# A change to a kernel

A Trainium2 kernel in Tile. Each change is traced through the code before it is run; then its result is given, and at the end why.

## The inputs

The reference program's inputs, by name, type and shape:

~~~text
L0_attn_x: float32 [1, 2048, 512]
L0_attn_ln1_g: float32 [512]
L0_attn_ln1_b: float32 [512]
L0_attn_ln2_g: float32 [512]
L0_attn_ln2_b: float32 [512]
L0_attn_tm_decay: float32 [512]
L0_attn_tm_first: float32 [512]
L0_attn_tm_mk: float32 [1, 1, 512]
L0_attn_tm_mv: float32 [1, 1, 512]
L0_attn_tm_mr: float32 [1, 1, 512]
L0_attn_Wk: float32 [512, 512]
L0_attn_Wv: float32 [512, 512]
L0_attn_Wr: float32 [512, 512]
L0_attn_Wo: float32 [512, 512]
L0_attn_cm_mk: float32 [1, 1, 512]
L0_attn_cm_mr: float32 [1, 1, 512]
L0_attn_Wkey: float32 [2048, 512]
L0_attn_Wval: float32 [512, 2048]
L0_attn_Wcr: float32 [512, 512]
L0_ffn_w_gate_up: float32 [4096, 512]
L0_ffn_w_down: float32 [512, 2048]
~~~

## The kernel

This version passes the check below.

~~~python
from collections import deque
from contextlib import ExitStack
import concourse.bass as bass
import concourse.tile as tile
from concourse import mybir
from concourse._compat import with_exitstack
from concourse.masks import make_identity
F32 = mybir.dt.float32
AF = mybir.ActivationFunctionType
ALU = mybir.AluOpType
I32 = mybir.dt.int32
SYNC = mybir.DependencyInfo(mybir.DependencyClass.Sync, mybir.DependencyReason.SCHED_ONLY)
P = 128
H = 512
NC = H // P
TB = 512
NT = TB // P
HB = TB // 2
EPS = 1e-5
PLAIN = 2
WAIT = 5
STEP = 1.72
SHARE = 0.88
WARM = 44
PP0 = -1e38
LN1G, LN1B, LN2G, LN2B, FIRST, MK, MV, MR, CK, CR = range(10)
NVEC = 10
WK, WV, WR, WO, WCR = range(5)
WKEY = 5
WVAL = 9
WG = 13
WU = 17
NW = 21
A11, A12, A22, A21, S1, S2, S3, S4 = range(8)
B11, B12, B21, B22, T1, T2, T4 = range(7)
T3 = B12
@with_exitstack
def rwkv_ffn_kernel(
    ctx: ExitStack,
    tc: tile.TileContext,
    x: bass.AP,
    vecs: bass.AP,
    w: bass.AP,
    wd: bass.AP,
    out: bass.AP,
):
    nc = tc.nc
    ntok = x.shape[0]
    NB = ntok // TB
    x_t = x.rearrange("(b t p) h -> b p t h", t=NT, p=P)
    out_t = out.rearrange("(b t p) h -> b p t h", t=NT, p=P)
    const = ctx.enter_context(tc.tile_pool(name="const", bufs=1))
    wring = ctx.enter_context(tc.tile_pool(name="wring", bufs=12))
    tokp = ctx.enter_context(tc.tile_pool(name="tokp", bufs=5))
    opp = ctx.enter_context(tc.tile_pool(name="opp", bufs=3))
    up = ctx.enter_context(tc.tile_pool(name="up", bufs=6))
    small = ctx.enter_context(tc.tile_pool(name="small", bufs=3))
    ps = ctx.enter_context(tc.tile_pool(name="ps", bufs=8, space=bass.MemoryType.PSUM))
    dram = ctx.enter_context(tc.tile_pool(name="dram", bufs=1, space=bass.MemoryType.DRAM))
    mixes = ctx.enter_context(ExitStack())
    htp = mixes.enter_context(tc.tile_pool(name="htp", bufs=2))
    prep = mixes.enter_context(tc.tile_pool(name="prep", bufs=6))
    pools = {"q": mixes.enter_context(tc.tile_pool(name="qp", bufs=30))}
    def q_tile(name):
        return pools["q"].tile([P, 2, HB], F32, tag="q", name=name)
    def u_tile(name):
        return up.tile([P, 2, HB], F32, tag="u", name=name)
    def tok_tile(name):
        return tokp.tile([P, NT, H], F32, tag="tok", name=name)
    def bank():
        return ps.tile([P, 2, HB], F32, tag="ps", name="ps")
    def scratch(name, n):
        return [
            dram.tile([P, 2 * HB], F32, tag=f"{name}_{k}", name=f"{name}_{k}") for k in range(n)
        ]
    def flat(t):
        return t.rearrange("p a b -> p (a b)")
    def parts(n):
        return [flat(w[n, k]) for k in range(4)]
    sums, sources = {}, {}
    for n in range(NW):
        sources[n], sums[n] = parts(n), scratch(f"sum{n}", 4)
    for k in range(4):
        sources["d", k] = [wd[q, k] for q in range(4)]
        sums["d", k] = scratch(f"d{k}", 4)
    for q in (A11, A12, A22, S1, S2, S3, S4):
        sources["dd", q] = [wd[q, k] if q < 4 else sums["d", k][q - 4] for k in range(4)]
        sums["dd", q] = scratch(f"dd{q}", 4)
    latest = []
    def paced(load):
        if latest:
            tc.add_manual_dep(load.ins, latest[0], SYNC, reason="pace")
    def raw_quarters(n, eng):
        raw = []
        for k in range(4):
            t = wring.tile([P, 2, HB], F32, tag="w", name="w")
            eng.dma_start(t, w[n, k])
            raw.append(t)
        return raw
    def prepare(n, own):
        raw = []
        for k in range(4):
            t = prep.tile([P, 2, HB], F32, tag="raw", name="raw") if own else q_tile("q")
            paced(nc.gpsimd.dma_start(flat(t), sources[n][k]))
            raw.append(t)
        yield 1
        a11, a12, a22, a21 = raw
        for k, o, i0, i1, op in (
            (0, a22, a21, a22, ALU.add),
            (2, a21, a11, a21, ALU.subtract),
            (1, a11, a22, a11, ALU.subtract),
            (3, a12, a12, a11, ALU.subtract),
        ):
            tt(o, i0, i1, op)
            nc.gpsimd.dma_start(sums[n][k], flat(o))
            yield
    def ring(src):
        t = wring.tile([P, 2, HB], F32, tag="w", name="w")
        nc.sync.dma_start(flat(t), src)
        return t
    def weight(n, q):
        if q >= 4:
            need_sums(n)
            return ring(sums[n][q - 4])
        return ring(sources[n][q])
    def down_weight(q, k):
        if k >= 4:
            need_sums(("dd", q))
            src = sums["dd", q][k - 4]
        elif q >= 4:
            need_sums(("d", k))
            src = sums["d", k][q - 4]
        else:
            src = wd[q, k]
        return ring(src).rearrange("p a (h c) -> p (a h) c", c=P)
    def load_x(b, queues=None):
        t = tok_tile("x")
        for k in range(NT):
            eng = queues[k] if queues else nc.sync
            paced(eng.dma_start(t[:, k, :], x_t[b][:, k, :]))
        return t
    spent = [0.0]
    slack = [0.0]
    put_off = deque()
    hot = deque()
    background = deque()
    def cost(n, fixed=0.135, per=0.00107):
        spent[0] += max(0.17, fixed + per * n)
    def later(fn, ticks=1):
        put_off.append([ticks - 1, fn])
    def flush_one():
        put_off.popleft()[1]()
    def flush():
        while put_off:
            flush_one()
    def step(item, wait):
        try:
            r = next(item[1])
        except StopIteration:
            item[4].remove(item)
            finished.add(item[2])
            return True
        return True if wait or r is None else None
    def run_one(wait):
        blocked = False
        for item in list(hot)[:1] + list(background)[:3]:
            ready = item[0]
            if ready is not None and not item[3]:
                if blocked or not ready():
                    blocked = True
                    continue
                item[3] = True
            if step(item, wait):
                return True
        assert not wait
        return False
    finished = set()
    preps = deque()
    credit = [0.0, 0.0]
    def prep_one():
        item = preps[0]
        if item[1] > 0:
            return False
        try:
            if next(item[2]) is not None:
                item[1] = WAIT
        except StopIteration:
            preps.popleft()
            finished.add(("sums", item[0]))
            if len(preps) > 1 and item[3] > 1:
                begin(preps[1])
            elif preps:
                begin(preps[0])
        return True
    def begin(item):
        if not item[4]:
            item[4] = True
            next(item[2])
            item[1] = WAIT
    def prepare_all(ns, own, depth):
        empty = not preps
        for n in ns:
            preps.append([n, 0, prepare(n, own), depth, False])
        if empty:
            for item in list(preps)[:depth]:
                begin(item)
    def need_sums(n):
        while ("sums", n) not in finished:
            begin(preps[0])
            preps[0][1] = 0
            prep_one()
    def due():
        for item in put_off:
            item[0] -= 1
        while put_off and put_off[0][0] < 0:
            put_off.popleft()[1]()
    def tick(length=STEP):
        for item in preps:
            item[1] -= 1
        slack[0] = max(min(slack[0] + SHARE * length - spent[0], 2.5), -2.5)
        spent[0] = 0.0
        credit[0] = min(credit[0] + credit[1], 2.0)
        while slack[0] > 0 and (hot or background or preps):
            go = False
            if preps and credit[0] >= 1 and prep_one():
                credit[0] -= 1
                go = True
            elif hot or background:
                go = run_one(False)
            slack[0] -= spent[0]
            spent[0] = 0.0
            if not go:
                break
    def push(name, gen, ready=None):
        background.append([ready, gen, name, False, background])
    def urgent(name, gen):
        hot.append([None, gen, name, False, hot])
    def need(name):
        while name not in finished:
            run_one(True)
        slack[0] = min(slack[0], 0.0)
        spent[0] = 0.0
    xin = {0: load_x(0, (nc.sync, nc.scalar, nc.sync, nc.scalar))}
    vec = const.tile([P, NVEC, NC], F32, name="vec")
    nc.scalar.dma_start(vec, vecs)
    first = {WK: raw_quarters(WK, nc.sync)}
    first[WR] = raw_quarters(WR, nc.scalar)
    first[WV] = raw_quarters(WV, nc.sync)
    ident = const.tile([P, P], F32, name="ident")
    make_identity(nc, ident)
    warm = const.tile([P, 1], F32, name="warm")
    nc.vector.memset(warm, 0.0)
    nc.scalar.activation(warm, warm, AF.Exp)
    pt = ps.tile([P, 2, HB], F32, tag="ps", name="warm")
    for _ in range(WARM):
        nc.tensor.transpose(pt[:, 0, 0:P], ident, ident)
    onem = const.tile([P, 5, NC], F32, name="onem")
    nfirst = const.tile([P, NC], F32, name="nfirst")
    def constants():
        nc.vector.tensor_scalar(onem, vec[:, MK : CR + 1, :], -1.0, 1.0, ALU.mult, ALU.add)
        nc.vector.tensor_scalar(nfirst, vec[:, FIRST, :], -1.0, PP0, ALU.mult, ALU.add)
    carry = {}
    for s in "ab":
        carry[s] = const.tile([P, NC, 1], F32, name=f"carry_{s}")
        nc.vector.memset(carry[s], 0.0)
    def vcol(row, c):
        return vec[:, row, c : c + 1]
    def size(ap):
        n = 1
        for d in ap.shape[1:]:
            n *= d
        return n
    def tt(out, a, b, op):
        nc.vector.tensor_tensor(out, a, b, op)
        cost(size(out))
    def ts(out, *args):
        nc.vector.tensor_scalar(out, *args)
        cost(size(out), 0.1, 0.00085)
    def stt(out, *args):
        nc.vector.scalar_tensor_tensor(out, *args)
        cost(size(out))
    def moments(src, mv):
        for t in range(src.shape[1]):
            st = small.tile([P, 6], F32, tag="st", name="st")
            nc.vector.bn_stats(st, src[:, t, :])
            nc.vector.bn_aggr(mv[:, t, :], st)
            cost(512)
            cost(0)
            yield
    def rsqrt(v, y, n):
        a = small.tile([P, n], F32, tag=f"a{n}", name="a")
        yi = y.bitcast(I32)
        ts(yi, v.bitcast(I32), 1, None, ALU.logical_shift_right)
        ts(yi, yi, -1.0, float(0x5F3759DF), ALU.mult, ALU.add)
        yield
        for _ in range(3):
            stt(a, y, -0.5, y, ALU.mult, ALU.mult)
            tt(a, a, v, ALU.mult)
            stt(y, a, 1.5, y, ALU.add, ALU.mult)
            yield
    def scaled(src, dst, mv, rstd):
        for t in range(NT):
            ts(
                dst[:, t, :],
                src[:, t, :],
                mv[:, t, 0:1],
                rstd[:, t : t + 1],
                ALU.subtract,
                ALU.mult,
            )
            yield
    def transposed(h, evacuate):
        for c in range(NC):
            pt = bank()
            flat = pt.rearrange("p a b -> p (a b)")
            for t in range(NT):
                nc.tensor.transpose(
                    flat[:, t * P : (t + 1) * P], h[:, t, c * P : (c + 1) * P], ident
                )
            evacuate(c, flat)
            spent[0] += 0.4
            yield
    def shifted_norm(s, h, hT, g, b):
        nc.vector.tensor_copy(hT[:, :, 0:1], carry[s])
        cost(0)
        def evacuate(c, pt):
            nc.scalar.activation(
                hT[:, c, 1:], pt, AF.Identity, bias=vcol(b, c), scale=vcol(g, c)
            )
        yield from transposed(h, evacuate)
        yield 1
        nc.vector.tensor_copy(carry[s], hT[:, :, TB : TB + 1])
        cost(0)
    def sums_of(B):
        for o, i0, i1 in (T1, B12, B11), (T2, B22, T1), (T4, B21, T2), (T3, B22, B12):
            tt(B[o], B[i0], B[i1], ALU.subtract)
            yield
    live_ops = [0]
    def op_free():
        return live_ops[0] < 3
    def op_tile(name):
        assert op_free(), name
        live_ops[0] += 1
        m = opp.tile([P, 7, 2, HB], F32, tag="op", name=name)
        return m, {k: m[:, k] for k in range(7)}
    def op_done():
        live_ops[0] -= 1
    def mix(key, hT, row, plain=False):
        m, B = op_tile("mix")
        B["key"] = key
        ops[key] = B
        def dst(c):
            k = c // 2
            return m[:, 2 * k : 2 * k + 2, c % 2, :]
        def shifted(c):
            nc.scalar.activation(
                dst(c),
                hT[:, c, 0:TB].rearrange("p (j t) -> p j t", j=2),
                AF.Copy,
                scale=onem[:, row - MK, c : c + 1],
            )
        def mixed(c):
            stt(
                dst(c),
                hT[:, c, 1:].rearrange("p (j t) -> p j t", j=2),
                vcol(row, c),
                dst(c),
                ALU.mult,
                ALU.add,
            )
        shifted(0)
        shifted(1)
        yield 1
        for c in range(NC):
            mixed(c)
            if c + 2 < NC:
                shifted(c + 2)
            yield
        finished.add(B["key"])
        if not plain:
            yield from sums_of(B)
    held = []
    def release():
        while held:
            pop_held()
    def pop_held():
        if held:
            length, step = held.pop(0)
            step()
            tick(length)
    def unit(weights, Bs, sink, by_token, done=None, free=None, loose=False):
        acc, tmp = {}, {}
        last = len(weights) - 1
        def product(z, a, b, first, between=None):
            if first:
                acc[z] = bank()
            pz = acc[z]
            wt = [weight(n, a) for n in weights]
            for g, wg in enumerate(wt):
                act = Bs[g][b]
                for m in range(2):
                    for k in range(2):
                        lo = slice(m * P, (m + 1) * P)
                        lhsT = act[:, k, lo] if by_token else wg[:, k, lo]
                        rhs = wg[:, k, :] if by_token else act[:, k, :]
                        mm = nc.tensor.matmul(
                            pz[:, m, :],
                            lhsT=lhsT,
                            rhs=rhs,
                            start=first and g == 0 and m == 0 and k == 0,
                            stop=g == last and k == 1,
                            skip_group_check=True,
                        )
                latest[:] = [mm.ins.name]
                due()
                if g < last:
                    tick()
                    if between is not None and g > 0:
                        between()
        def snapshot(name):
            tmp[name] = u_tile(name)
            nc.scalar.copy(tmp[name], acc["z"])
        def add(z, name):
            tt(tmp[name], acc[z], tmp[name], ALU.add)
        def step1():
            product("z", A11, B11, True, pop_held)
            snapshot("s1")
        def step2():
            product("v", A12, B21, True)
            add("v", "s1")
            sink(0, 0, tmp["s1"])
        def step3():
            product("z", S2, T2, False)
            snapshot("u2")
        def step4():
            product("x", S4, B22, True)
        def step5():
            product("z", S1, T1, False)
            snapshot("u4")
            def rest():
                add("x", "u4b")
                sink(0, 1, tmp["u4b"])
            def both():
                tt(tmp["u2"], tmp["u2"], tmp["u4"], ALU.subtract)
                if loose:
                    tmp["u4c"] = u_tile("u4c")
                    nc.vector.tensor_copy(tmp["u4c"], tmp["u4"])
                    cost(2 * HB)
                tmp["u4b"] = tmp["u4"]
                rest()
            later(both, 1)
        def step6():
            if loose:
                product("y", S3, T3, True)
                add("y", "u4c")
                sink(1, 1, tmp["u4c"])
                return
            product("z", S3, T3, False)
            sink(1, 1, acc["z"])
        def step7():
            if loose:
                tt(tmp["u2"], tmp["u2"], tmp["u4c"], ALU.add)
            product("z", A22, T4, loose)
            add("z", "u2")
            sink(1, 0, tmp["u2"])
            if free is not None:
                free()
            if done is not None:
                later(done, 2)
        order = (step1, step2, None, step3, step4, None, step5)
        if last > 0:
            order = (step1, step4, step3, step2, step5)
        for s in order:
            if s is None:
                pop_held()
            else:
                s()
                tick()
        held.extend(((STEP, step6), (STEP, step7)))
        if loose:
            release()
            flush()
    def plain_unit(n, B, sink, by_token, done=None, free=None, halfway=None):
        wq = first.pop(n, None) or raw_quarters(n, nc.sync)
        acc = {}
        quads = [(i, j) for i in range(2) for j in range(2)]
        if halfway:
            order = [(kc, [(i, j)]) for j in range(2) for kc in range(NC) for i in range(2)]
        else:
            order = [(kc, [q]) for q in quads for kc in range(NC)]
        for at, (kc, qs) in enumerate(order):
            kb, k = divmod(kc, 2)
            if halfway and at == 2 * NC - 2:
                halfway()
            for i, j in qs:
                if kc == 0:
                    acc[i, j] = bank()
                act = B[(B11, B12, B21, B22)[2 * kb + j]]
                wg = wq[(A11, A12, A21, A22)[2 * i + kb]]
                for m in range(2):
                    lo = slice(m * P, (m + 1) * P)
                    mm = nc.tensor.matmul(
                        acc[i, j][:, m, :],
                        lhsT=act[:, k, lo] if by_token else wg[:, k, lo],
                        rhs=wg[:, k, :] if by_token else act[:, k, :],
                        start=kc == 0 and m == 0,
                        stop=kc == NC - 1,
                        skip_group_check=True,
                    )
                latest[:] = [mm.ins.name]
                if kc % 2 == 1:
                    due()
                if kc == NC - 1:
                    sink(i, j, acc[i, j])
                if kc % 2 == 1:
                    tick()
        if free is not None:
            free()
        if done is not None:
            later(done, 2)
    class Lazy:
        def __init__(self, key, plain=False):
            self.key = key
            self.sums = () if plain else (T1, T2, T3, T4)
        def __getitem__(self, b):
            while self.key not in ops:
                assert put_off, self.key
                flush()
            if b in self.sums:
                while (*self.key, "t") not in finished:
                    run_one(True)
            return ops[self.key][b]
    def product_of(b, n, name, sink, by_token, done=None, free=op_done):
        if (b, name) not in ops:
            flush()
        plain = b < PLAIN and n <= WO
        B = Lazy((b, name), plain)
        if name != "g":
            need((b, name))
        if plain:
            plain_unit(
                n, B, sink, by_token, done, free, second_half if (b, name) == (0, "k") else None
            )
        else:
            unit([n], [B], sink, by_token, done, free)
    x1s, ops, hTs = {}, {}, {}
    def residual(b, xb, cols):
        x1 = tok_tile("x1")
        x1s[b] = x1
        for t, (mean, scale) in enumerate(cols):
            shift = small.tile([P, 1], F32, tag="shift", name="shift")
            stt(shift, mean, -1.0, scale, ALU.mult, ALU.mult)
            nc.scalar.activation(x1[:, t, :], xb[:, t, :], AF.Identity, bias=shift, scale=scale)
            spent[0] += 0.4
            yield
    def affine(var, mv):
        n = mv.shape[1]
        ts(var[:, :n], mv[:, :, 1], EPS, None, ALU.add)
        ts(var[:, n : 2 * n], mv[:, :, 1], 1.0 + EPS, EPS * EPS, ALU.mult, ALU.add)
    def time_norm(b):
        xb = xin.pop(b)
        mv = small.tile([P, NT, 2], F32, tag="mv", name="mv")
        yield from moments(xb, mv)
        var = small.tile([P, 2 * NT], F32, tag="var2", name="var2")
        affine(var, mv)
        two = small.tile([P, 2 * NT], F32, tag="two", name="two")
        yield from rsqrt(var, two, 2 * NT)
        rstd, both = two[:, :NT], two[:, NT:]
        h = tok_tile("h")
        yield from scaled(xb, h, mv, both)
        hT = htp.tile([P, NC, TB + 1], F32, tag="hT", name="hT_a")
        hTs[b, "a"] = hT
        tails[b] = residual(b, xb, [(mv[:, t, 0:1], rstd[:, t : t + 1]) for t in range(NT)])
        yield 1
        yield from shifted_norm("a", h, hT, LN1G, LN1B)
    def first_block():
        xb = xin.pop(0)
        hT = htp.tile([P, NC, TB + 1], F32, tag="hT", name="hT_a")
        hTs[0, "a"] = hT
        h = tok_tile("h")
        m, B = op_tile("mix")
        ops[0, "k"] = B
        finished.add((0, "k"))
        mhalf = const.tile([P, 4], F32, name="mhalf")
        nc.vector.memset(mhalf, -0.5)
        cols = []
        def normed(j):
            mv = small.tile([P, 2, 2], F32, tag="mv", name="mv")
            yield from moments(xb[:, 2 * j : 2 * j + 2, :], mv)
            var = small.tile([P, 4], F32, tag="var2", name="var2")
            affine(var, mv)
            two = small.tile([P, 4], F32, tag="two", name="two")
            nc.gpsimd.tensor_tensor(two, var, mhalf, ALU.pow)
            yield
            for t in range(2):
                cols.append((mv[:, t, 0:1], two[:, t : t + 1]))
                ts(
                    h[:, 2 * j + t, :],
                    xb[:, 2 * j + t, :],
                    mv[:, t, 0:1],
                    two[:, 2 + t : 3 + t],
                    ALU.subtract,
                    ALU.mult,
                )
                yield
        def mixed(j, other):
            at = slice(j * HB, (j + 1) * HB)
            by_one = slice(j * HB + 1, (j + 1) * HB + 1)
            for c in range(NC):
                pt = bank()
                for t in range(2):
                    nc.tensor.transpose(
                        pt[:, 0, t * P : (t + 1) * P],
                        h[:, 2 * j + t, c * P : (c + 1) * P],
                        ident,
                    )
                nc.scalar.activation(
                    hT[:, c, by_one],
                    pt[:, 0, :],
                    AF.Identity,
                    bias=vcol(LN1B, c),
                    scale=vcol(LN1G, c),
                )
                d = m[:, 2 * (c // 2) + j, c % 2, :]
                nc.scalar.activation(d, hT[:, c, at], AF.Copy, scale=onem[:, 0, c : c + 1])
                stt(d, hT[:, c, by_one], vcol(MK, c), d, ALU.mult, ALU.add)
                next(other, None)
        one, two = normed(0), normed(1)
        for _ in range(3):
            next(one)
        next(two)
        for _ in one:
            pass
        constants()
        nc.vector.tensor_copy(hT[:, :, 0:1], carry["a"])
        next(two)
        next(two)
        mixed(0, two)
        for _ in two:
            pass
        def second():
            mixed(1, iter(()))
            tails[0] = residual(0, xb, cols)
            nc.vector.tensor_copy(carry["a"], hT[:, :, TB : TB + 1])
            finished.add("norm0")
            slack[0] = spent[0] = 0.0
        return second
    tails = {}
    def push_residual(b):
        def run():
            yield from tails.pop(b)
        push(("x1", b), run(), lambda: f"norm{b}" in finished)
    def time_mix(b, name):
        row = {"k": MK, "r": MR, "v": MV}[name]
        yield from mix((b, name), hTs[b, "a"], row, b < PLAIN)
    def push_mix(b, name, gen):
        norm = f"normb{b}" if name in ("cr", "ck") else f"norm{b}"
        push((b, name, "t"), gen, lambda: norm in finished and op_free())
    qs = {}
    def k_unit(b):
        q = qs[b] = {}
        def sink(i, j, c):
            r = q_tile("r")
            for o in range(2):
                n = 2 * i + o
                nc.scalar.activation(
                    r[:, o, :], c[:, o, :], AF.Relu, bias=nfirst[:, n : n + 1], scale=-1.0
                )
            e = q_tile("e")
            q[i, j] = e
            nc.scalar.activation(e, r, AF.Exp, scale=-1.0)
            nc.scalar.activation(r, r, AF.Exp)
            later(lambda: stt(e, e, 0.5, r, ALU.mult, ALU.mult), 2)
        product_of(b, WK, "k", sink, False)
    def r_unit(b):
        q = qs[b]
        def sink(i, j, c):
            sg = q_tile("sg")
            nc.scalar.activation(sg, c, AF.Tanh, scale=0.5)
            later(lambda: stt(q[i, j], sg, 1.0, q[i, j], ALU.add, ALU.mult), 1)
        product_of(b, WR, "r", sink, False)
    def hidden_sums(key, q, plain=False):
        B = {B11: q[0, 0], B12: q[0, 1], B21: q[1, 0], B22: q[1, 1]}
        ops[key] = B
        if not plain:
            for t in (T1, T2, T4):
                B[t] = q_tile("t")
            urgent((*key, "t"), sums_of(B))
    def v_unit(b):
        q = qs[b]
        def sink(i, j, c):
            tt(q[i, j], c, q[i, j], ALU.mult)
        def done():
            hidden_sums((b, "g"), q, b < PLAIN)
        product_of(b, WV, "v", sink, False, done)
    def block_view(t, i, j):
        return t[:, 2 * j : 2 * j + 2, i * HB : (i + 1) * HB]
    def out_unit(b):
        need(("x1", b))
        def sink(i, j, c):
            v = block_view(x1s[b], i, j)
            tt(v, c, v, ALU.add)
        product_of(b, WO, "g", sink, True, free=None)
    gates = {}
    def channel_norm(b):
        x1 = x1s[b]
        mv = small.tile([P, NT, 2], F32, tag="mv", name="mv")
        yield from moments(x1, mv)
        var = small.tile([P, NT], F32, tag="var", name="var")
        ts(var, mv[:, :, 1], EPS, None, ALU.add)
        rstd = small.tile([P, NT], F32, tag="rstd", name="rstd")
        yield from rsqrt(var, rstd, NT)
        h = tok_tile("h")
        yield from scaled(x1, h, mv, rstd)
        hT = htp.tile([P, NC, TB + 1], F32, tag="hT", name="hT_b")
        hTs[b, "b"] = hT
        yield 1
        yield from shifted_norm("b", h, hT, LN2G, LN2B)
    def channel_mix(b, name):
        yield from mix((b, name), hTs[b, "b"], {"cr": CR, "ck": CK}[name])
    def gate_unit(b):
        def sink(i, j, c):
            s = q_tile("sr")
            nc.scalar.activation(s, c, AF.Tanh, scale=0.5)
            gates[b, i, j] = s
        product_of(b, WCR, "cr", sink, True)
    def up_unit(b, g):
        s = {}
        def sink(i, j, c):
            t = q_tile("s")
            nc.scalar.activation(t, c, AF.Silu)
            s[i, j] = t
        unit(
            [WKEY + g],
            [Lazy((b, "ck"))],
            sink,
            False,
            lambda: hidden_sums((b, g), s),
            op_done if g == 3 else None,
        )
    resid = [dram.tile([P, NT, H], F32, tag=f"res{b}", name=f"res{b}") for b in range(NB)]
    def down_unit(b):
        def sink(i, j, c):
            s = gates.pop((b, i, j))
            stt(s, s, 1.0, c, ALU.add, ALU.mult)
            v = block_view(x1s[b], i, j)
            stt(v, s, 0.5, v, ALU.mult, ALU.add)
        def done():
            nc.sync.dma_start(resid[b], x1s.pop(b))
        unit(
            [WVAL + g for g in range(4)],
            [Lazy((b, g)) for g in range(4)],
            sink,
            True,
            done,
            loose=b == NB - 1,
        )
    rs = {}
    loads = {}
    def load_resid(b):
        r = tok_tile("resid")
        paced(nc.sync.dma_start(r, resid[b]))
        loads[b] = r, load_x(b)
    def ffn_in(b):
        r, xr = loads.pop(b)
        for t in range(NT):
            tt(r[:, t, :], r[:, t, :], xr[:, t, :], ALU.add)
            yield
        rs[b] = r
        mv = small.tile([P, NT, 2], F32, tag="mv", name="mv")
        yield from moments(r, mv)
        var = small.tile([P, NT], F32, tag="var", name="var")
        ts(var, mv[:, :, 1], EPS, None, ALU.add)
        rstd = small.tile([P, NT], F32, tag="rstd", name="rstd")
        yield from rsqrt(var, rstd, NT)
        z = tok_tile("z")
        yield from scaled(r, z, mv, rstd)
        m, B = op_tile("zT")
        ops[b, "z"] = B
        yield 1
        def evacuate(c, pt):
            k = c // 2
            nc.scalar.copy(
                m[:, 2 * k : 2 * k + 2, c % 2, :], pt.rearrange("p (j t) -> p j t", j=2)
            )
        yield from transposed(z, evacuate)
        finished.add((b, "z"))
        yield 1
        yield from sums_of(B)
    gated = {}
    def ffn_gate(b, g):
        s = gated[b, g] = {}
        def sink(i, j, c):
            t = q_tile("s")
            nc.scalar.activation(t, c, AF.Silu)
            s[i, j] = t
        unit([WG + g], [Lazy((b, "z"))], sink, False)
    def ffn_up(b, g):
        s = gated.pop((b, g))
        hid = hidden.setdefault(b, {})
        def sink(i, j, c):
            q = (B11, B12, B21, B22)[2 * i + j]
            if q not in hid:
                hid[q] = hidden_tile()
            tt(hid[q][:, g], c, s[i, j], ALU.mult)
            if g == 3:
                made.add((b, q))
                if q in (B11, B22):
                    quarter_sums(b, 0 if q == B11 else 1)
        def done():
            if g == 0:
                for t in (T1, T2, T4):
                    hid[t] = hidden_tile()
            urgent((b, "f", g), sums_of({t: hid[t][:, g] for t in hid}))
            if g == 3:
                made.update((b, t) for t in (T1, T2, T4, "T3"))
        unit([WU + g], [Lazy((b, "z"))], sink, False, done, op_done if g == 3 else None)
    hidden, made, asked = {}, set(), set()
    room = {}
    DOWN = ((A11, B11), (S4, B22), (S2, T2), (A12, B21), (S1, T1), (S3, T3), (A22, T4))
    def hidden_tile():
        return room["hidden"].tile([P, 4, 2, HB], F32, tag="hid", name="hid")
    def last_room():
        room["hidden"] = ctx.enter_context(tc.tile_pool(name="hidden", bufs=7))
        pools["q"] = ctx.enter_context(tc.tile_pool(name="fq", bufs=15))
        more = ctx.enter_context(tc.tile_pool(name="more", bufs=1))
        m, _ = op_tile("quads")
        tiles = [m[:, k] for k in range(7)]
        tiles.append(more.tile([P, 2, HB], F32, name="quad"))
        tiles = [t.rearrange("p a (h c) -> p (a h) c", c=P) for t in tiles]
        room["sets"] = tiles[:4], tiles[4:]
    def quarters(t):
        return {2 * k + m: t[:, :, k, m * P : (m + 1) * P] for k in range(2) for m in range(2)}
    def quarter_operand(b, n):
        x = quarters(hidden[b][DOWN[n][1]])
        new = room["sets"][n % 2]
        x[T1], x[T2], x[T4] = new[:3]
        x["T3"] = new[3] if n < 2 else x[B12]
        return x
    def quarter_sums(b, n):
        x = quarter_operand(b, n)
        asked.add((b, n))
        def run():
            for o, i0, i1 in (T1, B12, B11), (T2, B22, T1), (T4, B21, T2), ("T3", B22, B12):
                tt(x[o], x[i0], x[i1], ALU.subtract)
                yield
        urgent((b, "quarters", n), run())
    def down_product(b, sink, final):
        base = {}
        def summed(n, r):
            def add(o, i, j=None):
                tt(base[o], base[i], r if j is None else base[j], ALU.add)
            if n == 0:
                base["p1"] = r
            elif n == 1:
                base["p3"] = r
            elif n == 2:
                base["u2"] = r
                add("u2", "u2", "p1")
            elif n == 3:
                add("p1", "p1")
                sink(0, 0, base["p1"])
            elif n == 4:
                base["u4"] = r
                add("u4", "u4", "u2")
                add("p3", "p3", "u4")
                sink(0, 1, base["p3"])
            elif n == 5:
                add("u4", "u4")
                sink(1, 1, base["u4"])
                add("u2", "u2")
                if final:
                    sink(1, 0, base["u2"])
            elif final:
                sink(1, 0, r, True)
            else:
                add("u2", "u2")
                sink(1, 0, base["u2"])
        def steps(n):
            a, t = DOWN[n]
            st = {}
            x = quarter_operand(b, n)
            def product(dst, q, k, first):
                if k in (T1, T2, T4, "T3"):
                    while (b, n) not in asked:
                        flush_one()
                    while (b, "quarters", n) not in finished:
                        run_one(True)
                wt = down_weight(a, q)
                for g in range(4):
                    mm = nc.tensor.matmul(
                        dst,
                        lhsT=x[k][:, g, :],
                        rhs=wt[:, g, :],
                        start=first and g == 0,
                        stop=g == 3,
                        skip_group_check=True,
                    )
                latest[:] = [mm.ins.name]
                due()
            def keep(n, m):
                nc.scalar.copy(st["r"][:, m, n * P : (n + 1) * P], st["z"])
            def first():
                st["r"] = u_tile("r")
                st["z"] = flat(bank())[:, :P]
                product(st["z"], A11, B11, True)
                keep(0, 0)
            def second():
                st["y"] = flat(bank())[:, : 2 * P].rearrange("p (m c) -> p m c", m=2)
                product(st["y"][:, 0, :], A12, B21, True)
            def third():
                product(st["z"], S2, T2, False)
                keep(1, 0)
            def fourth():
                product(st["y"][:, 1, :], S4, B22, True)
            def fifth():
                product(st["z"], S1, T1, False)
                keep(0, 1)
                def rest():
                    r = st["r"]
                    tt(r[:, 0, P:], r[:, 0, P:], r[:, 1, :P], ALU.subtract)
                    tt(r[:, :, :P], st["y"], r[:, :, :P], ALU.add)
                later(rest, 1)
            def sixth():
                product(st["z"], S3, "T3", False)
                keep(1, 1)
            def seventh():
                product(st["z"], A22, T4, False)
                r = st["r"]
                tt(r[:, 0, P:], st["z"], r[:, 0, P:], ALU.add)
                if n + 2 < 7:
                    quarter_sums(b, n + 2)
                summed(n, r)
            return first, second, third, fourth, fifth, sixth, seventh
        half = STEP / 2
        for n in range(7):
            t = DOWN[n][1]
            while (b, t if t != T3 else "T3") not in made:
                flush_one()
            one = steps(n)
            one[0]()
            tick(half)
            pop_held()
            one[1]()
            tick(half)
            pop_held()
            for k in range(2, 5):
                one[k]()
                tick(half)
            held.extend((half, k) for k in one[5:])
    def ffn_down(b):
        final = b == NB - 1
        def sink(i, j, c, last=False):
            v = block_view(rs[b], i, j)
            tt(v, c, v, ALU.add)
            if final and (i, j) == (1, 0) and not last:
                return
            eng = nc.sync if final else nc.gpsimd
            eng.dma_start(
                out_t[b][:, 2 * j : 2 * j + 2, i * HB : (i + 1) * HB],
                rs[b][:, 2 * j : 2 * j + 2, i * HB : (i + 1) * HB],
            )
        down_product(b, sink, final)
    early = [WCR] + [WKEY + g for g in range(4)] + [WVAL + g for g in range(4)]
    late = [n + g for g in range(4) for n in (WG, WU)] + [("dd", A11)]
    late += [("d", k) for k in range(4)] + [("dd", q) for q in (S4, S2, A12, S1, S3, A22)]
    ctx.enter_context(
        tc.manual_schedule(
            engines={mybir.EngineType.PE, mybir.EngineType.DVE, mybir.EngineType.Activation}
        )
    )
    second_half = first_block()
    for n in "rv":
        push_mix(0, n, time_mix(0, n))
    push_residual(0)
    credit[1] = 0.5
    k_unit(0)
    prepare_all(early, False, 2)
    xin[1] = load_x(1)
    push("norm1", time_norm(1))
    for n in "krv":
        push_mix(1, n, time_mix(1, n))
    push_residual(1)
    r_unit(0)
    v_unit(0)
    k_unit(1)
    out_unit(0)
    push("normb0", channel_norm(0))
    push_mix(0, "cr", channel_mix(0, "cr"))
    push_mix(0, "ck", channel_mix(0, "ck"))
    r_unit(1)
    v_unit(1)
    prepare_all([WK, WR, WV, WO] + late, True, 1)
    for b in range(NB):
        nxt = b + 2 < NB
        if nxt:
            xin[b + 2] = load_x(b + 2)
        if b == NB - 1:
            load_resid(0)
        gate_unit(b)
        if b + 1 < NB:
            out_unit(b + 1)
        need((b, "ck"))
        if nxt:
            push(f"norm{b + 2}", time_norm(b + 2))
        for g in range(4):
            up_unit(b, g)
            if b == 1 and g == 0:
                credit[1] = 0.55
            if g == 0:
                if nxt:
                    push_mix(b + 2, "k", time_mix(b + 2, "k"))
                    push_residual(b + 2)
                    push_mix(b + 2, "r", time_mix(b + 2, "r"))
                if b + 1 < NB:
                    push(f"normb{b + 1}", channel_norm(b + 1))
                if nxt:
                    push_mix(b + 2, "v", time_mix(b + 2, "v"))
                if b + 1 < NB:
                    push_mix(b + 1, "cr", channel_mix(b + 1, "cr"))
                    push_mix(b + 1, "ck", channel_mix(b + 1, "ck"))
        if b == NB - 1:
            push((0, "z", "t"), ffn_in(0), op_free)
        down_unit(b)
        if nxt:
            for n, u in (("k", k_unit), ("r", r_unit), ("v", v_unit)):
                u(b + 2)
    while preps:
        need_sums(preps[-1][0])
    mixes.close()
    last_room()
    for b in range(NB):
        for g in range(4):
            if b == 0 or g > 0:
                need((b, "z"))
                ffn_gate(b, g)
            if g == 0 and b + 1 < NB:
                load_resid(b + 1)
            ffn_up(b, g)
            if g == 1 and b + 1 < NB:
                push((b + 1, "z", "t"), ffn_in(b + 1), op_free)
        if b + 1 < NB:
            need((b + 1, "z"))
            ffn_gate(b + 1, 0)
        ffn_down(b)
    release()
    flush()
def _layout(inputs):
    import numpy as np
    def get(name):
        return np.asarray(inputs["L0_" + name])
    x = np.ascontiguousarray(get("attn_x").reshape(-1, H))
    names = ["ln1_g", "ln1_b", "ln2_g", "ln2_b", "tm_first", "tm_mk", "tm_mv", "tm_mr", "cm_mk", "cm_mr"]
    vecs = np.stack([get("attn_" + n).reshape(NC, P).T for n in names], axis=1)
    gu = get("ffn_w_gate_up")
    half = gu.shape[0] // 2
    gate, up = gu[:half], gu[half:]
    key, val, down = get("attn_Wkey"), get("attn_Wval"), get("ffn_w_down")
    blocks = [get("attn_" + n) for n in ("Wk", "Wv", "Wr", "Wo", "Wcr")]
    blocks += [key[j * H : (j + 1) * H] for j in range(4)]
    blocks += [val[:, j * H : (j + 1) * H] for j in range(4)]
    blocks += [gate[j * H : (j + 1) * H] for j in range(4)]
    blocks += [up[j * H : (j + 1) * H] for j in range(4)]
    def quarter(m, i, j):
        q = m[i * HB : (i + 1) * HB, j * HB : (j + 1) * HB]
        return q.T.reshape(2, P, HB).transpose(1, 0, 2)
    w = np.stack(
        [
            np.stack([quarter(m, i, j) for i, j in ((0, 0), (0, 1), (1, 1), (1, 0))])
            for m in blocks
        ]
    )
    def quarter_quarter(i, j, m, k):
        at = slice(i * HB + m * P, i * HB + (m + 1) * P)
        lo = j * HB + k * P
        q = [down[at, g * H + lo : g * H + lo + P].T for g in range(4)]
        return np.stack(q, axis=1).reshape(P, 4 * P)
    places = ((0, 0), (0, 1), (1, 1), (1, 0))
    wd = np.stack(
        [np.stack([quarter_quarter(i, j, m, k) for m, k in places]) for i, j in places]
    )
    return {
        "x": x,
        "vecs": np.ascontiguousarray(vecs),
        "w": np.ascontiguousarray(w),
        "wd": np.ascontiguousarray(wd),
    }
def kernel(**inputs):
    import concourse.bacc as bacc
    from concourse.bass_utils import run_bass_kernel_spmd
    shape = tuple(inputs["L0_attn_x"].shape)
    nc = bacc.Bacc("TRN2", target_bir_lowering=False, num_devices=1)
    arrays, args = {}, []
    for name, a in _layout(inputs).items():
        arrays[f"in_{name}"] = a
        args.append(
            nc.dram_tensor(f"in_{name}", a.shape, mybir.dt.from_np(a.dtype), kind="ExternalInput").ap()
        )
    o = nc.dram_tensor("out_0", arrays["in_x"].shape, F32, kind="ExternalOutput").ap()
    with tile.TileContext(nc) as tc:
        rwkv_ffn_kernel(tc, *args, o)
    r = run_bass_kernel_spmd(nc, [arrays], core_ids=[0])
    return r.results[0]["out_0"].reshape(shape)
~~~

## The check

Each version is built for the chip and then run in the instruction-level simulator with its race detector on. The run must end, and the outputs must be finite and agree with the reference within bounds. A version can fail by a data race, a semaphore race, a deadlock, NaN or inf, wrong values, a read of memory that it has not written, or a refusal by the build. The simulator fills memory that was never written with NaN and refuses most reads of bytes that still belong to an earlier tile. Tile gives a tile its slot at its first write; tiles of one tag take their slots in the order in which the code first writes them, while other ready work may be reordered; a deadlock over slots is found when the kernel is built. The race detector takes semaphore waits and drains, with what follows from them, as order. Queue order serves between TensorE's matmuls and transposes, except in the row-tile case below; on another engine it does not order a compute instruction's write after an earlier compute instruction's read, whatever the distance. It also counts as data races, when nothing orders them, two engines on one PSUM bank and 32-partition quadrant, reads included; two matmuls from different row tiles of one tiling mode into one bank and quadrant; and two Pool instructions in which different Q7 cores both read or both write the same 16 partitions, the cores being counted from each operand's start partition. A wait on an engine's compute instruction covers its earlier compute instructions. Most reads of SBUF or PSUM bytes last written under another tensor's name are refused, padding included.

## Change 1, to the kernel above

~~~diff
--- before.py
+++ after.py
@@ -17,8 +17,9 @@
 NT = TB // P
 HB = TB // 2
 EPS = 1e-5
-PLAIN = 2
+PLAIN = 1
 WAIT = 5
+DEPTH = 3
 STEP = 1.72
 SHARE = 0.88
 WARM = 44
@@ -86,6 +87,7 @@
     for q in (A11, A12, A22, S1, S2, S3, S4):
         sources["dd", q] = [wd[q, k] if q < 4 else sums["d", k][q - 4] for k in range(4)]
         sums["dd", q] = scratch(f"dd{q}", 4)
+    AFTER = {("dd", q): [("d", k) for k in range(4)] for q in (S1, S2, S3, S4)}
     latest = []
     def paced(load):
         if latest:
@@ -97,23 +99,26 @@
             eng.dma_start(t, w[n, k])
             raw.append(t)
         return raw
-    def prepare(n, own):
-        raw = []
-        for k in range(4):
-            t = prep.tile([P, 2, HB], F32, tag="raw", name="raw") if own else q_tile("q")
-            paced(nc.gpsimd.dma_start(flat(t), sources[n][k]))
-            raw.append(t)
+    def prepare(n):
+        a11, a12, a22, a21 = sources[n]
+        t1, t2 = prep_tile(), prep_tile()
+        for t, src in (t1, a21), (t2, a22):
+            paced(nc.gpsimd.dma_start(t, src))
         yield 1
-        a11, a12, a22, a21 = raw
-        for k, o, i0, i1, op in (
-            (0, a22, a21, a22, ALU.add),
-            (2, a21, a11, a21, ALU.subtract),
-            (1, a11, a22, a11, ALU.subtract),
-            (3, a12, a12, a11, ALU.subtract),
-        ):
-            tt(o, i0, i1, op)
-            nc.gpsimd.dma_start(sums[n][k], flat(o))
+        for t in t1, t2:
+            nc.scalar.activation(t, t, AF.Copy, scale=-1.0)
             yield
+        def add(t, src, k):
+            nc.gpsimd.dma_start(t, src, accum_op=ALU.add)
+            yield
+            nc.gpsimd.dma_start(sums[n][k], t)
+            yield
+        yield from add(t2, t1, 0)
+        yield from add(t1, a11, 2)
+        yield from add(t2, a11, 1)
+        yield from add(t2, a12, 3)
+    def prep_tile():
+        return prep.tile([P, 2 * HB], F32, tag="raw", name="raw")
     def ring(src):
         t = wring.tile([P, 2, HB], F32, tag="w", name="w")
         nc.sync.dma_start(flat(t), src)
@@ -177,52 +182,48 @@
     finished = set()
     preps = deque()
     credit = [0.0, 0.0]
+    flying = []
+    def take():
+        while preps and len(flying) < DEPTH:
+            n = preps[0]
+            if n in AFTER and any(("sums", k) not in finished for k in AFTER[n]):
+                return
+            preps.popleft()
+            gen = prepare(n)
+            next(gen)
+            flying.append([n, WAIT, gen])
+    def prep_step(item):
+        flying.remove(item)
+        try:
+            next(item[2])
+            flying.append(item)
+        except StopIteration:
+            finished.add(("sums", item[0]))
     def prep_one():
-        item = preps[0]
-        if item[1] > 0:
-            return False
-        try:
-            if next(item[2]) is not None:
-                item[1] = WAIT
-        except StopIteration:
-            preps.popleft()
-            finished.add(("sums", item[0]))
-            if len(preps) > 1 and item[3] > 1:
-                begin(preps[1])
-            elif preps:
-                begin(preps[0])
-        return True
-    def begin(item):
-        if not item[4]:
-            item[4] = True
-            next(item[2])
-            item[1] = WAIT
-    def prepare_all(ns, own, depth):
-        empty = not preps
-        for n in ns:
-            preps.append([n, 0, prepare(n, own), depth, False])
-        if empty:
-            for item in list(preps)[:depth]:
-                begin(item)
+        take()
+        for item in flying:
+            if item[1] <= 0:
+                prep_step(item)
+                return True
+        return False
     def need_sums(n):
         while ("sums", n) not in finished:
-            begin(preps[0])
-            preps[0][1] = 0
-            prep_one()
+            take()
+            prep_step(next((item for item in flying if item[0] == n), flying[0]))
     def due():
         for item in put_off:
             item[0] -= 1
         while put_off and put_off[0][0] < 0:
             put_off.popleft()[1]()
     def tick(length=STEP):
-        for item in preps:
+        for item in flying:
             item[1] -= 1
         slack[0] = max(min(slack[0] + SHARE * length - spent[0], 2.5), -2.5)
         spent[0] = 0.0
-        credit[0] = min(credit[0] + credit[1], 2.0)
-        while slack[0] > 0 and (hot or background or preps):
+        credit[0] = min(credit[0] + credit[1], 4.0)
+        while slack[0] > 0 and (hot or background or preps or flying):
             go = False
-            if preps and credit[0] >= 1 and prep_one():
+            if credit[0] >= 1 and prep_one():
                 credit[0] -= 1
                 go = True
             elif hot or background:
@@ -331,10 +332,17 @@
         yield 1
         nc.vector.tensor_copy(carry[s], hT[:, :, TB : TB + 1])
         cost(0)
+    def sums_in(B, t3):
+        tt(B[T1], B[B11], B[B12], ALU.subtract)
+        yield
+        stt(B[T2], B[B22], -1.0, B[T1], ALU.mult, ALU.subtract)
+        yield
+        tt(B[T4], B[B21], B[T2], ALU.add)
+        yield
+        tt(B[t3], B[B22], B[B12], ALU.subtract)
+        yield
     def sums_of(B):
-        for o, i0, i1 in (T1, B12, B11), (T2, B22, T1), (T4, B21, T2), (T3, B22, B12):
-            tt(B[o], B[i0], B[i1], ALU.subtract)
-            yield
+        yield from sums_in(B, T3)
     live_ops = [0]
     def op_free():
         return live_ops[0] < 3
@@ -644,6 +652,8 @@
             nc.vector.tensor_copy(carry["a"], hT[:, :, TB : TB + 1])
             finished.add("norm0")
             slack[0] = spent[0] = 0.0
+            take()
+            credit[1] = 1.6
         return second
     tails = {}
     def push_residual(b):
@@ -841,9 +851,7 @@
         x = quarter_operand(b, n)
         asked.add((b, n))
         def run():
-            for o, i0, i1 in (T1, B12, B11), (T2, B22, T1), (T4, B21, T2), ("T3", B22, B12):
-                tt(x[o], x[i0], x[i1], ALU.subtract)
-                yield
+            yield from sums_in(x, "T3")
         urgent((b, "quarters", n), run())
     def down_product(b, sink, final):
         base = {}
@@ -961,9 +969,10 @@
                 rs[b][:, 2 * j : 2 * j + 2, i * HB : (i + 1) * HB],
             )
         down_product(b, sink, final)
-    early = [WCR] + [WKEY + g for g in range(4)] + [WVAL + g for g in range(4)]
-    late = [n + g for g in range(4) for n in (WG, WU)] + [("dd", A11)]
-    late += [("d", k) for k in range(4)] + [("dd", q) for q in (S4, S2, A12, S1, S3, A22)]
+    preps.extend([WK, WR, WV, WCR, WO] + [n + g for n in (WKEY, WVAL) for g in range(4)])
+    preps.extend(n + g for g in range(4) for n in (WG, WU))
+    preps.extend([("d", k) for k in range(4)])
+    preps.extend(("dd", q) for q in (A11, A12, A22, S1, S2, S3, S4))
     ctx.enter_context(
         tc.manual_schedule(
             engines={mybir.EngineType.PE, mybir.EngineType.DVE, mybir.EngineType.Activation}
@@ -973,9 +982,7 @@
     for n in "rv":
         push_mix(0, n, time_mix(0, n))
     push_residual(0)
-    credit[1] = 0.5
     k_unit(0)
-    prepare_all(early, False, 2)
     xin[1] = load_x(1)
     push("norm1", time_norm(1))
     for n in "krv":
@@ -990,7 +997,7 @@
     push_mix(0, "ck", channel_mix(0, "ck"))
     r_unit(1)
     v_unit(1)
-    prepare_all([WK, WR, WV, WO] + late, True, 1)
+    credit[1] = 0.7
     for b in range(NB):
         nxt = b + 2 < NB
         if nxt:
@@ -1005,8 +1012,6 @@
             push(f"norm{b + 2}", time_norm(b + 2))
         for g in range(4):
             up_unit(b, g)
-            if b == 1 and g == 0:
-                credit[1] = 0.55
             if g == 0:
                 if nxt:
                     push_mix(b + 2, "k", time_mix(b + 2, "k"))
@@ -1025,8 +1030,8 @@
         if nxt:
             for n, u in (("k", k_unit), ("r", r_unit), ("v", v_unit)):
                 u(b + 2)
-    while preps:
-        need_sums(preps[-1][0])
+    while preps or flying:
+        need_sums(preps[-1] if preps else flying[-1][0])
     mixes.close()
     last_room()
     for b in range(NB):
~~~

### Trace

1. Hunks, in order.
 - `PLAIN = 1`, `DEPTH = 3`: block 1 moves from `plain_unit` to `unit` for WK, WR, WV and WO.
 - `AFTER`: (dd, S1..S4) wait for all four ("d", k) in the issue list.
 - `prepare`: two `raw` tiles [128,512] instead of four, negated on ScalarE, summed by accumulating Pool-queue DMAs, stored to `sums[n]`.
 - Bookkeeping: `flying`, `take`, `prep_step`, `prep_one`, `need_sums`, `tick`.
 - `sums_in`: T1 and T2 are formed otherwise; used by `sums_of` and `quarter_sums`.
 - `second` calls `take()` and sets credit 1.6; `preps` is filled with WK, WR, WV, WCR, WO and the rest; credit 0.7 later; the closing loop is `while preps or flying`.

2. Algebra of the weights. Before: S1 = a21+a22, S3 = a11-a21, S2 = S1-a11, S4 = a12-S2. Now t1 = -a21 and t2 = -a22. `add(t2, t1, 0)` gives t2 = -S1, stored at index 0. `add(t1, a11, 2)` gives a11-a21 = S3. `add(t2, a11, 1)` gives a11-S1 = -S2. `add(t2, a12, 3)` gives a12-S2 = S4. S1 and S2 are therefore negated. Are they matched?

3. Operands. Before: T1 = B12-B11, T2 = B22-T1, T4 = B21-T2, T3 = B22-B12. Now T1' = B11-B12 = -T1. The `stt` takes (in0, scalar, in1, op0, op1), as in `stt(a, y, -0.5, y, ...)`, so T2' = -B22-T1' = -T2. T4 = B21+T2' is unchanged, and so is T3. The products are `product("z", S1, T1...)` and `product("z", S2, T2...)`: both signs cancel. S3·T3, S4·B22 and A22·T4 carry no flipped factor. B12 is overwritten as T3 only in the last operation, after T1 has read it.

4. The two-level product. ("dd", S1) takes its four quarters from `sums["d", k][0]`, now -S1 for each k, and the outer operand is `hidden[b][T1]`, negated by `sums_of`. The inner level flips S1, S2 with T1, T2 again by `sums_in(x, "T3")`. For n ≥ 2 `x["T3"]` is `x[B12]`, again written last. `summed` needs no change of sign.

5. Are the accumulating DMAs legal? The Trainium skill's DMA page ties accumulation to the GpSimd queue, and `nc.gpsimd.dma_start(t, src, accum_op=ALU.add)` is on it. Both sides are fp32, so nothing is cast; shapes are [128,512] everywhere (`flat(w[n,k])`, `wd[q,k]`, the scratch tiles, `t1`). No PSUM operand appears. Each destination element is named once.

6. Ordering of one item. The same skill page warns that an accumulate reads its destination and writes later, so every other access of those bytes needs a semaphore wait. Sequence: load t1, t2; ScalarE rewrites each; t2 += t1; store t2; t1 += a11; store t1; t2 += a11; store t2; t2 += a12; store t2. Each neighbour pair on t2 is write-write, write-read or read-write on a named tile, and t1 += a11 follows the read of t1 by the first accumulate. All are tracked tile accesses for which Tile emits the semaphore waits, DMA to DMA included. Each accumulate is a write to `t`, so even if its hidden read were not recorded, the write-after-write edge orders it behind the last writer, and a later write is ordered behind it. No unordered pair remains.

7. Slots of `raw`. `take` holds `len(flying) < DEPTH`, so 3 items × 2 tiles = 6 = `bufs`. First trip: WK, WR, WV take six slots. Tile 7 (WCR) is first written only after an item has raised StopIteration, when all its stores are already in the code. Could a younger item finish first, so that tile 7 waits on an item with work still to come? `prep_step` removes and appends, so steps rotate, the older staying ahead; `need_sums` drives the named item, and the needs come in order WK, WR, WV, WCR, WO, WKEY and on, the oldest each time. Even otherwise two slots really are free. ScalarE is in code order, and its negation follows loads that depend only on earlier code (`paced` names an earlier matmul). No cycle.

8. `take` and `AFTER`. (d,0..3) precede dd A11, A12, A22; S1 then stops `take` until the four d items finish. An unfinished d item is in `flying` at that point, so `flying[0]` in `need_sums` exists. Hence every preparation item's read of `sums["d", k]` is in the code after its store. The closing loop ends with both lists empty, before `mixes.close()` drops `prep`. Credit is 0 until `second`, so nothing is taken earlier; when both lists are empty `prep_one` returns False and the branch falls to `run_one` or ends.

9. Block 1 as `unit`. `k_unit(1)` calls `weight(WK, S2)`, whose `need_sums(WK)` emits all stores before `ring` reads them. Steps 6 and 7 stay in `held`; `out_unit(0)` is plain and pops nothing. Does step 7 then lack its inputs? `u2` and `z` stay live; `both` runs by `due` or the flush. `r_unit(1)` pops step 6 after its step 2 and step 7 after its step 4. `q[1,1]` and `q[1,0]` are thus written by the k sinks before r's own held sinks, which run in `v_unit(1)`. One bank, z, is held over a plain unit that takes one bank at a time here: well below 8.

10. Op tiles, limit 3. k0, r0, v0 are freed by plain units at once, so k1, r1, v1 can all be made. k1 is freed in `r_unit(1)`, r1 in `v_unit(1)`, v1 in `gate_unit(0)`. At the gate v1, cr0 and ck0 make 3: `need((0, "cr"))` can proceed, and `need((0, "ck"))` too. No assertion in `run_one` is met.

11. `out_unit(1)`: v's `done` is queued by its step 7, popped in `gate_unit(0)`, and `product_of` flushes, so `ops[1, "g"]` exists; its T tiles come from `q_tile` and `urgent` sums, with `Lazy` waiting on "t". Its held sinks run in `up_unit(0, 0)`, before `channel_norm(1)` is pushed. The early items no longer use the 30 `q` slots, which leaves room for the three more T tiles.

12. Block 0. `Lazy(..., plain)` reads B12 without waiting for the sums, and `time_mix(0)` passes plain true, so `mix` skips `sums_of` and T3 never overwrites B12 there. `first` still supplies WK, WR, WV in twelve ring slots; WO is loaded raw.

13. SBUF: pool sizes are unchanged, and a `raw` tile is still 2 KiB per partition.

14. Weighing. Signs cancel at both levels, slots match DEPTH, and stores precede reads in the code. The riskiest new access is the accumulate into t2 right after the store that reads t2; the tracked read-write and write-write edges of `nc.gpsimd.dma_start(t, src, accum_op=ALU.add)` close it. What remains is the SBUF-to-SBUF accumulate as a build form and the changed interleaving of slots. The forecast is a pass.

Verdict before the run: it passes the check (chance of passing: 82 in 100).

### Result

The version passed the check.

## Why change 1 passed

A near version produced NaN or inf:

~~~text
NonfiniteError: d3_3_186 has 65536 nan elements, 100%
~~~

From that version to this one (the hunks that bear on the fault; 6 others are left out):

~~~diff
--- before.py
+++ after.py
@@ -87,4 +88,5 @@
         sources["dd", q] = [wd[q, k] if q < 4 else sums["d", k][q - 4] for k in range(4)]
         sums["dd", q] = scratch(f"dd{q}", 4)
+    AFTER = {("dd", q): [("d", k) for k in range(4)] for q in (S1, S2, S3, S4)}
     latest = []
     def paced(load):
@@ -181,36 +183,32 @@
     preps = deque()
     credit = [0.0, 0.0]
+    flying = []
+    def take():
+        while preps and len(flying) < DEPTH:
+            n = preps[0]
+            if n in AFTER and any(("sums", k) not in finished for k in AFTER[n]):
+                return
+            preps.popleft()
+            gen = prepare(n)
+            next(gen)
+            flying.append([n, WAIT, gen])
+    def prep_step(item):
+        flying.remove(item)
+        try:
+            next(item[2])
+            flying.append(item)
+        except StopIteration:
+            finished.add(("sums", item[0]))
     def prep_one():
-        item = preps[0]
-        if item[1] > 0:
-            return False
-        try:
-            if next(item[2]) is not None:
-                item[1] = WAIT
-        except StopIteration:
-            preps.popleft()
-            finished.add(("sums", item[0]))
-            if len(preps) > 1 and item[3] > 1:
-                begin(preps[1])
-            elif preps:
-                begin(preps[0])
-        return True
-    def begin(item):
-        if not item[4]:
-            item[4] = True
-            next(item[2])
-            item[1] = WAIT
-    def prepare_all(ns, depth):
-        empty = not preps
-        for n in ns:
-            preps.append([n, 0, prepare(n), depth, False])
-        if empty:
-            for item in list(preps)[:depth]:
-                begin(item)
+        take()
+        for item in flying:
+            if item[1] <= 0:
+                prep_step(item)
+                return True
+        return False
     def need_sums(n):
         while ("sums", n) not in finished:
-            begin(preps[0])
-            preps[0][1] = 0
-            prep_one()
+            take()
+            prep_step(next((item for item in flying if item[0] == n), flying[0]))
     def due():
         for item in put_off:
@@ -970,7 +970,8 @@
             )
         down_product(b, sink, final)
-    early = [WCR] + [WKEY + g for g in range(4)] + [WVAL + g for g in range(4)]
-    late = [n + g for g in range(4) for n in (WG, WU)] + [("dd", A11)]
-    late += [("d", k) for k in range(4)] + [("dd", q) for q in (S4, S2, A12, S1, S3, A22)]
+    preps.extend([WK, WR, WV, WCR, WO] + [n + g for n in (WKEY, WVAL) for g in range(4)])
+    preps.extend(n + g for g in range(4) for n in (WG, WU))
+    preps.extend([("d", k) for k in range(4)])
+    preps.extend(("dd", q) for q in (A11, A12, A22, S1, S2, S3, S4))
     ctx.enter_context(
         tc.manual_schedule(
@@ -999,5 +998,5 @@
     r_unit(1)
     v_unit(1)
-    prepare_all([WK, WR, WV, WO] + late, 2)
+    credit[1] = 0.7
     for b in range(NB):
         nxt = b + 2 < NB
~~~

The order of the prepared sums could break most easily. `sources["dd", q]` for S1 to S4 is `sums["d", k][q - 4]`, so those items must load only after all four `("d", k)` items have stored. Tile orders a load behind a store only if the store is earlier in the code. `take` returns while any name in `AFTER[n]` is not in `finished`, and a name gets there only at StopIteration, after its fourth store. A11, A12 and A22 read `wd` and need no such wait.

The near version ran the late list at depth 2. When `("d", 2)` ended, `begin(preps[1])` started `("dd", S4)` while `("d", 3)` had stored nothing. Its first load is a21, `sums["d", 3][3]`, hence `d3_3_186` with 128 × 512 = 65536 NaN elements. The other load, a22, is `sums["d", 2][3]`, already stored, which fits the single name.

The kernel before the change was protected by the depth 1 of its late list: there `begin(preps[0])` came only after the previous item had finished. The rule that a load must follow its store in the code comes from the code and the message; the NaN fill is the check's.

The trace in hindsight. Step 8 decided it: `take` stops at S1, so every preparation item's read of `sums["d", k]` follows its store. Step 7 is false in "the oldest each time": in the closing loop, once `("dd", S4)` is in `flying`, `need_sums` steps it ahead of any older item there. No further tile is requested by then, so its slot conclusion stands. Step 14 names the accumulate as the riskiest access; the near run failed at the ordering closed in step 8. The pass settles that the SBUF-to-SBUF accumulate builds and that the simulator accepts its ordering; a chip run is not run. Step 6 rests on Tile's tracking of an accumulate, which no printed line shows.

To carry over. When a change starts preparation items ahead of one another, check for each item whose source is another item's DRAM result that its first load is emitted after that item's last store, at the new depth.
